# A change to a kernel

A Trainium2 kernel in raw Bass. Each change is traced through the code before it is run; then its result is given, and at the end why.

## The inputs

The reference program's inputs, by name, type and shape:

~~~text
x: float32 [128, 32, 128]
condB_theta: float32 [128]
condB_phi: float32 [128]
itok_B_0_7: int32 [128]
itok_B_0_15: int32 [128]
condB_safetyscore: float32 [128]
L1_cond_Wi: float32 [8, 128, 512]
L1_cond_bi: float32 [8, 512]
L1_cond_Wo: float32 [8, 512, 128]
L1_cond_bo: float32 [8, 128]
L1_cond_gamma: float32 [8, 128]
L1_cond_beta: float32 [8, 128]
L2_cond_down_W: float32 [32, 128]
L2_cond_down_b: float32 [32]
L2_cond_up_W: float32 [128, 32]
L2_cond_up_b: float32 [128]
L2_cond_expert_W: float32 [16, 32, 32]
L2_cond_expert_b: float32 [16, 32]
L2_cond_domain_emb: float32 [16, 32]
L2_cond_ln_gamma: float32 [128]
L2_cond_ln_beta: float32 [128]
L3_cond_U: float32 [128, 32]
L3_cond_V: float32 [128, 32]
L3_cond_safety_bias: float32 [128]
L3_cond_gate_w1: float32 [32, 128]
L3_cond_gate_b1: float32 [32]
L3_cond_gate_w2: float32 [1, 32]
L3_cond_gate_b2: float32 [1]
L3_cond_resp_w: float32 [128, 32]
L3_cond_resp_b: float32 [128]
~~~

## The kernel

This version passes the check below. Parts that the changes do not touch are left out, as marked.

~~~python
import concourse.bass as bass
from concourse import mybir
from contextlib import ExitStack
def cond_seq_program(nc, x, expert1_col, expert1_row, expert2_col, expert2_row, angles, l1_w, l1_vec,
                     dom_w, rows, ln_rows, const_f, tokmask, params, param_at, out):
    f32, bf16, i32 = mybir.dt.float32, mybir.dt.bfloat16, mybir.dt.int32
    ALU, ACT, AX = mybir.AluOpType, mybir.ActivationFunctionType, mybir.AxisListType
    B, S, D = x.shape
    E1 = l1_w.shape[2]
    E3 = 3 * E1
    IC = l1_w.shape[3] // D
    A = param_at["down_wt"][2]
    E2 = dom_w.shape[0]
    R = param_at["gate_w1t"][2]
    Q = 4
    W = (B + E1 * (Q - 1)) // Q
    NSLOT = W * Q
    WP = -(-W // 4) * 4
    NP = 128
    SC = 8
    NX = S // SC
    PS = 3
    NPERM = (S + PS - 1) // PS
    NK = 4
    NY = 4
    GPQ = 4
    NQ = B * S // (NP * GPQ)
    TQ = NP * GPQ
    TWO_PI_HI, TWO_PI_LO = 6.28125, 0.0019353071795864769
    MAGIC = float(3 * 2 ** 22)
    EPS1, EPS2, EPS3 = 1e-12, 1e-5, 1e-8
    KNOB = min(max(1.0, 0.1), 1.0)
# ... lines 33 to 38 left out
    with ctx:
        def sb(name, shape, dt=f32):
            return ctx.enter_context(nc.sbuf_tensor(name, shape, dt))
        def sem(name):
            return ctx.enter_context(nc.semaphore(name))
        cst = sb("cst", [NP, c_n])
        def const(name, p=NP):
            a, b = c_at[name]
            return cst[0:p, a:b]
# ... lines 48 to 51 left out
        def param(name):
            p, a, n = param_at[name]
            return prm[0:p, a:a + n]
# ... lines 55 to 84 left out
        hT = sb("hT", [D, 2, IC * NP])
        bst, mv = sb("bst", [NP, 6]), sb("mv", [NP, 2, 2])
        ve, rstd = sb("ve", [NP, 2]), sb("rstd", [NP, 2])
        yg = sb("yg", [NP, D])
        y1 = sb("y1", [NP, NY, D])
        mhalf = sb("mhalf", [NP, GPQ])
        phalf = sb("phalf", [NP, 1])
        Z, Zp, Zs = sb("Z", [2 * A, 2 * A]), sb("Zp", [2 * A, 2 * A]), sb("Zs", [2 * A, 2 * A])
        gsv = sb("gsv", [2 * A, 8])
        dG = sb("dG", [B, A * A])
# ... lines 95 to 110 left out
        M = sb("M", [D, D])
# ... lines 112 to 123 left out
        bk = [ctx.enter_context(nc.psum_tensor(f"bank{i}", [128, 512], f32)) for i in range(8)]
        names = """ld_const ld_ids ld_ang ld_mask ld_prm ld_wi ld_wo ld_vec ld_rows ld_ids2 ids_f oh1_done oh1r_done oh2r_done
            cnt_done wcount_a wcount_done start_mm start_done end_done ohw_a ohw_done rank_mm rank_done
            base_mm base_done place_done placed_done pl_mm pl_done ew_mm ew_done row_mm row_done bi_mm bi_done
            ang_a ang_b ang_c ang_d ang_e trig_done nst_done rot_a rot_done perm_mm perm_act perm_dve
            wi_staged mm1_done gelu_done mm2_done oh16_done bo24_done bst_done mv_done ve_done rstd_done yg_done y1_done
            half_done junk_done gram_mm z_done piv_done zs_done gpow_done t0_done gadd_done grec_done t_done
            diag_done dpow_done dadd_done drec_done ts_done post_pe post_cp e2f_a e2f_done e2g_done
            dG_done dwd_done dW_zero dW_done bias_mm bias_done eobd_zero zeros_done xp_done x1T_done down_done hid_done
# ... lines 133 to 136 left out
        s = {n: sem(n) for n in names + [f"ld_x{k}" for k in range(NX)]
             + [f"ld_x1_{k}" for k in range(NQ)] + [f"y1_stored_{k}" for k in range(NY)]}
        def after(eng, name, n):
            if not isinstance(n, int) or n > 0:
                eng.wait_ge(s[name], n)
        def ld(eng, dst, src, name):
            eng.dma_start(dst, src).then_inc(s[name], 16)
        x1_dram = nc.dram_tensor("layer1_out", ((B + NSLOT) * S, D), f32, kind="Internal").ap()
        dw_dram = nc.dram_tensor("dw_by_batch", (B, A * A), f32, kind="Internal").ap()
        block = ctx.enter_context(nc.Block())
        H = [[bk[0], bk[1]], [bk[2], bk[3]]]
        OT = [bk[4], bk[5], bk[6]]
        Z3 = [bk[3], bk[5]]
        def expert_regs(eng, name):
            regs = [[eng.alloc_register(f"{name}{k}{j}") for j in range(4)] for k in range(2)]
            def load(w):
                if w % 4 == 0:
                    eng.load(regs[w // 4 % 2], ew_i[0:1, w:w + 4])
            def at(w):
                return eng.snap(regs[w // 4 % 2][w % 4], min_val=0, max_val=E1 - 1)
            return load, at
        SLOTS = W + 4
        POST = A + 1
        def load_x1(eng, first):
            for k in range(NY):
                eng.wait_ge(s[f"y1_stored_{k}"], 16 * len(range(k, W, NY)))
            for i in range(first, NQ, 2):
                ld(eng, x1k[:, i, :].rearrange("p (g d) -> p g d", g=GPQ),
                   x1_dram[TQ * i:TQ * (i + 1)].rearrange("(g p) d -> p g d", p=NP), f"ld_x1_{i}")
        @block.sync
        def _(sp):
# ... lines 168 to 173 left out
            ld(sp, bank[:, 1, :, :], l1_w[:, 1], "ld_wo")
            ld(sp, vec[:, :, :, :], l1_vec.partition_broadcast(NP), "ld_vec")
            ld(sp, e2c_i[:, :], expert2_col, "ld_ids2")
            ld(sp, e2r_i[:, :], expert2_row.partition_broadcast(E2), "ld_ids2")
# ... lines 178 to 196 left out
        def _(pool):
# ... lines 198 to 205 left out
            for w in range(SLOTS):
                if w < A:
                    pool.wait_ge(s["piv_done"], w + 1)
                    pool.tensor_tensor(gsv[:, 0:1], Zp[:, w:w + 1], phalf[0:2 * A, :], ALU.pow)\
                        .then_inc(s["gpow_done"], 1)
                v = w - 3
                if 0 <= v < W:
                    pool.wait_ge(s["y1_done"], v + 1)
                    pool.indirect_dma_start(x1_dram, bass.IndirectOffsetOnAxis(row_i[:, v:v + 1], 0),
                                            y1[:, v % NY, :], None).then_inc(s[f"y1_stored_{v % NY}"], 16)
                v = w - 2
                if 0 <= v < W:
                    p = v % 2
                    pool.wait_ge(s["ve_done"], v + 1)
                    if v >= NY:
                        pool.wait_ge(s[f"y1_stored_{v % NY}"], 16 * (v // NY))
                    pool.tensor_tensor(rstd[:, p:p + 1], ve[:, p:p + 1], mhalf[:, 0:1], ALU.pow)\
                        .then_inc(s["rstd_done"], 1)
                if w == 2:
                    pool.wait_ge(s["e2g_done"], 1)
# ... lines 226 to 233 left out
            for i in range(NQ + 1):
                if i < NQ:
                    p = i % 2
                    pool.wait_ge(s["mv2_done"], i + 1)
                    after(pool, "y2_done", i - 1)
                    pool.tensor_scalar(ln2s[:, p, 0, :], mv2[:, p, :, 1], EPS2, None, ALU.add).then_inc(s["ve2_done"], 1)
                    pool.tensor_scalar(ln2s[:, p, 2, :], mv2[:, p, :, 0], -1.0, None, ALU.mult).then_inc(s["nmean2_done"], 1)
                    pool.wait_ge(s["ve2_done"], i + 1)
                    pool.tensor_tensor(ln2s[:, p, 1, :], ln2s[:, p, 0, :], mhalf[:, :], ALU.pow).then_inc(s["rstd2_done"], 1)
                    pool.wait_ge(s["nmean2_done"], i + 1)
                    pool.wait_ge(s["rstd2_done"], i + 1)
                    pool.tensor_tensor(ln2s[:, p, 3, :], ln2s[:, p, 2, :], ln2s[:, p, 1, :], ALU.mult).then_inc(s["nmr2_done"], 1)
                if i >= 1:
                    k, p = i - 1, (i - 1) % 2
                    pool.wait_ge(s["y2_done"], k + 1)
                    after(pool, "o_done", k - NK + 1)
                    v = x2k[:, k % NK, :].rearrange("p (g d) -> p g d", g=GPQ)
                    pool.tensor_tensor(v, y2[:, p, :].rearrange("p (g d) -> p g d", g=GPQ), g2, ALU.mult).then_inc(s["x2k_a"], 1)
                    pool.wait_ge(s["x2k_a"], k + 1)
                    pool.tensor_tensor(v, v, b2, ALU.add).then_inc(s["x2k_done"], 1)
        quad = xr[:, :, :].rearrange("b s (k r) -> b s k r", r=4)
        quad_in = xb[:, :, :].rearrange("b s (k r) -> b s k r", r=4)
        @block.scalar
        def _(act):
# ... lines 258 to 276 left out
            def stage(w):
                act_load(w)
                e = act_expert(w)
                after(act, "mm1_done", 2 * (w - 1))
                act.activation(wi_st[:, w % 2, :], bank[:, 0, bass.ds(e, 1), :].rearrange("p o n -> p (o n)"), ACT.Copy)\
                   .then_inc(s["wi_staged"], 1)
            for k in range(0, NPERM, 2):
                if k == 8:
                    act.wait_ge(s["bi_mm"], 1)
                    act.activation(biW[:, :, :].rearrange("p c w -> p (c w)"), bk[4][:, 0:IC * W], ACT.Copy)\
                       .then_inc(s["bi_done"], 1)
                if k == 10:
                    act.wait_ge(s["ew_done"], 1)
                    act.wait_ge(s["ld_wi"], 16)
                    stage(0)
                act.wait_ge(s["perm_mm"], k + 1)
                m = min(PS, S - k * PS)
                act.activation(xT[:, :, k * PS:k * PS + m, :],
                               bk[k % 4][:, 0:m * NSLOT].rearrange("p (s w q) -> p w s q", s=m, q=Q), ACT.Copy).then_inc(s["perm_act"], 1)
            def copies(n):
                act.wait_ge(s["post_pe"], n)
                for dst, src in (((tt_s[:, :, :].rearrange("k m r -> k (m r)"), bk[7][0:A, 0:2 * A]),),
                                 ((uo_t[:, :], bk[7][0:A, 0:D]), (ur[:, :], bk[7][0:A, D:D + A]),
                                  (vo[:, :], bk[7][:, D + A:D + 2 * A])),
                                 ((vv[:, :], bk[7][0:A, 0:A]), (p1[:, :], bk[7][0:A, A:A + D])),
                                 ((fm[:, :], bk[7][0:A, 0:D]),),
                                 ((M[:, :], bk[7][:, 0:D]),))[n - 1]:
                    last = act.activation(dst, src, ACT.Copy)
                last.then_inc(s["post_cp"], 1)
            act.wait_ge(s["ld_prm"], 16)
            act.wait_ge(s["bi_done"], 1)
            for w in range(SLOTS):
                if POST + 1 < w <= POST + 6:
                    copies(w - POST - 1)
                if w + 1 < W:
                    stage(w + 1)
                if w < W:
                    after(act, "mm2_done", w - 1)
                    for c in range(IC):
                        if c % 2 == 0:
                            act.wait_ge(s["mm1_done"], 2 * w + c // 2 + 1)
                        act.activation(hT[:, w % 2, c * NP:(c + 1) * NP], H[w % 2][c // 2][:, (c % 2) * NP:(c % 2 + 1) * NP],
                                       ACT.Gelu, bias=biW[:, c, w:w + 1]).then_inc(s["gelu_done"], 1)
                if w == POST + 7:
                    act.activation(saf[:, 1, :], safety, ACT.Tanh, scale=0.5).then_inc(s["saf_a"], 1)
            load_x1(act, 1)
            act.wait_ge(s["hb2_done"], 1)
            def gate_h1(k):
                act.wait_ge(s["h1_mm"], k + 1)
                after(act, "st_mm", k - 1)
                act.activation(h1[:, k % 2, :], bk[7][0:R, 0:GPQ * Q], ACT.Relu, bias=gb1[:, :],
                               scale=1.0 / S).then_inc(s["h1_done"], 1)
            def gate_tanh(k):
                act.wait_ge(s["st_mm"], k + 1)
                after(act, "sig_done", k)
                act.activation(stg[:, 0, :], bk[7][:, 64:64 + GPQ], ACT.Tanh, bias=hb2[:, :], scale=0.5)\
                   .then_inc(s["tanh_done"], 1)
            def x1_T(i):
                act.wait_ge(s["xp_done"], i + 1)
                after(act, "down_done", i - 1)
                act.activation(x1T[:, i % 2, :], bk[6][:, :], ACT.Copy).then_inc(s["x1T_done"], 1)
            def hidden(i):
                act.wait_ge(s["down_done"], i + 1)
                after(act, "eo_mm", i - 1)
                act.activation(hid[:, i % 2, :], bk[0][:, 0:GPQ * S], ACT.Gelu, bias=db4[:, :]).then_inc(s["hid_done"], 1)
            x1_T(0)
            hidden(0)
            x1_T(1)
            for i in range(NQ + 4):
                if 0 <= i - 4:
                    gate_tanh(i - 4)
                if i + 1 < NQ:
                    hidden(i + 1)
                if i + 2 < NQ:
                    x1_T(i + 2)
                if 1 <= i <= NQ:
                    k, p = i - 1, (i - 1) % 2
                    act.wait_ge(s["nmr2_done"], k + 1)
                    act.wait_ge(s["r2_done"], k + 1)
                    after(act, "y2T_done", k - 1)
                    after(act, "x2k_a", k - 1)
                    for g in range(GPQ):
                        last = act.activation(y2[:, p, g * D:(g + 1) * D], r2[:, p, g * D:(g + 1) * D], ACT.Identity,
                                              scale=ln2s[:, p, 1, g:g + 1], bias=ln2s[:, p, 3, g:g + 1])
                    last.then_inc(s["y2_done"], 1)
                if 0 <= i - 2 < NQ:
                    k, p = i - 2, i % 2
                    act.wait_ge(s["y2T_done"], k + 1)
                    after(act, "z_done3", k - 1)
                    after(act, "pool_done", k - 1)
                    act.activation(x2T[:, p, :], bk[4][:, :], ACT.Identity, scale=lnc[:, 0:1], bias=lnc[:, 1:2])\
                       .then_inc(s["x2T_done"], 1)
                if 0 <= i - 3 < NQ:
                    gate_h1(i - 3)
        @block.vector
        def _(dve):
            def split3(k, full, rest, parts):
                dve.tensor_copy(parts[:, 0, :], full).then_inc(s["rsp_a"], 1)
                dve.wait_ge(s["rsp_a"], k + 1)
                dve.tensor_tensor(rest[:, 0, :], full, parts[:, 0, :], ALU.subtract).then_inc(s["rsp_b"], 1)
                dve.wait_ge(s["rsp_b"], k + 1)
                dve.tensor_copy(parts[:, 1, :], rest[:, 0, :]).then_inc(s["rsp_c"], 1)
                dve.wait_ge(s["rsp_c"], k + 1)
                dve.tensor_tensor(rest[:, 1, :], rest[:, 0, :], parts[:, 1, :], ALU.subtract).then_inc(s["rsp_d"], 1)
                dve.wait_ge(s["rsp_d"], k + 1)
                dve.tensor_copy(parts[:, 2, :], rest[:, 1, :]).then_inc(s["rsp_done"], 1)
            dve.wait_ge(s["ld_ang"], 16)
            dve.tensor_scalar(ang[:, 2:4], ang[:, 0:2], 1.0 / (TWO_PI_HI + TWO_PI_LO), MAGIC, ALU.mult, ALU.add)\
               .then_inc(s["ang_a"], 1)
            dve.wait_ge(s["ang_a"], 1)
            dve.tensor_scalar(ang[:, 8:10], ang[:, 2:4], -MAGIC, None, ALU.add).then_inc(s["ang_b"], 1)
            dve.wait_ge(s["ang_b"], 1)
            dve.scalar_tensor_tensor(ang[:, 2:4], ang[:, 8:10], -TWO_PI_HI, ang[:, 0:2], ALU.mult, ALU.add)\
               .then_inc(s["ang_c"], 1)
            dve.wait_ge(s["ang_c"], 1)
            dve.scalar_tensor_tensor(ang[:, 4:6], ang[:, 8:10], -TWO_PI_LO, ang[:, 2:4], ALU.mult, ALU.add)\
               .then_inc(s["ang_d"], 1)
            dve.wait_ge(s["ang_d"], 1)
            dve.scalar_tensor_tensor(ang[:, 2:4], ang[:, 4:6], -1.0, ang[:, 4:6], ALU.mult, ALU.min).then_inc(s["ang_d"], 1)
            dve.wait_ge(s["ang_d"], 2)
            dve.tensor_scalar(ang[:, 6:8], ang[:, 2:4], float(3.14159265358979 / 2), None, ALU.add).then_inc(s["ang_e"], 1)
            dve.wait_ge(s["ld_ids"], 32)
            dve.tensor_copy(e1c[:, :], e1c_i[:, :])
            dve.tensor_copy(e1r[:, :], e1r_i[:, :]).then_inc(s["ids_f"], 1)
            dve.wait_ge(s["ld_const"], 16)
            dve.wait_ge(s["ids_f"], 1)
            dve.tensor_scalar(oh1r[:, :], e1r[:, :], const("part3", E3), None, ALU.is_equal).then_inc(s["oh1r_done"], 1)
            dve.tensor_scalar(oh1[:, :], const("expert"), e1c[:, :], None, ALU.is_equal).then_inc(s["oh1_done"], 1)
            dve.wait_ge(s["oh1r_done"], 1)
            dve.reduce_sum(cnt[:, 0:1], oh1r[:, :], axis=AX.X).then_inc(s["cnt_done"], 1)
            dve.wait_ge(s["cnt_done"], 1)
            dve.tensor_scalar(cnt[:, 3:4], cnt[:, 0:1], 1.0 / Q, (Q - 1) / Q - (Q - 1) / (2 * Q), ALU.mult, ALU.add)\
               .then_inc(s["wcount_a"], 1)
            dve.wait_ge(s["wcount_a"], 1)
            dve.tensor_scalar(cnt[:, 1:2], cnt[:, 3:4], MAGIC, -MAGIC, ALU.add, ALU.add).then_inc(s["wcount_done"], 1)
            dve.wait_ge(s["rank_mm"], 1)
            dve.tensor_tensor_reduce(out=rank[:, 0:E1], in0=bk[5][:, 0:E1], in1=oh1[:, :], scale=1.0, scalar=0.0,
                                     op0=ALU.mult, op1=ALU.add, accum_out=ang[:, 0:1]).then_inc(s["rank_done"], 1)
            dve.wait_ge(s["start_mm"], 1)
            dve.tensor_copy(cnt[:, 2:3], bk[4][0:E3, 500:501])
            dve.tensor_scalar(start4[:, :], bk[4][0:E3, 500:501], float(Q), None, ALU.mult).then_inc(s["start_done"], 1)
            dve.wait_ge(s["start_done"], 1)
            dve.tensor_tensor(cnt[:, 3:4], cnt[:, 2:3], cnt[:, 1:2], ALU.add).then_inc(s["end_done"], 1)
            dve.wait_ge(s["base_mm"], 1)
            dve.wait_ge(s["rank_done"], 1)
            dve.tensor_copy(ang[:, 1:2], bk[6][:, 0:1]).then_inc(s["base_done"], 1)
            dve.wait_ge(s["base_done"], 1)
            dve.tensor_scalar(place[:, :], const("slots"), ang[:, 0:1], ang[:, 1:2], ALU.subtract, ALU.is_equal)\
               .then_inc(s["place_done"], 1)
            dve.wait_ge(s["place_done"], 1)
            dve.scalar_tensor_tensor(placed[:, :], const("slots"), const("fromend"), place[:, :], ALU.add, ALU.mult)\
               .then_inc(s["placed_done"], 1)
            dve.tensor_scalar(ohw[:, 0, :], const("windows", E3), cnt[:, 2:3], None, ALU.is_ge)
            dve.wait_ge(s["end_done"], 1)
            dve.tensor_scalar(ohw[:, 1, :], const("windows", E3), cnt[:, 3:4], None, ALU.is_lt).then_inc(s["ohw_a"], 1)
            dve.wait_ge(s["ohw_a"], 1)
            dve.tensor_tensor(ohw[:, 0, :], ohw[:, 0, :], ohw[:, 1, :], ALU.mult).then_inc(s["ohw_done"], 1)
            dve.wait_ge(s["trig_done"], 1)
            dve.tensor_scalar(ang[:, 6:8], ang[:, 8:10], -1.0, None, ALU.mult).then_inc(s["nst_done"], 1)
            dve.wait_ge(s["nst_done"], 1)
            def perm_copy(k):
                dve.wait_ge(s["perm_mm"], k + 1)
                m = min(PS, S - k * PS)
                dve.tensor_copy(xT[:, :, k * PS:k * PS + m, :],
                                bk[k % 4][:, 0:m * NSLOT].rearrange("p (s w q) -> p w s q", s=m, q=Q)).then_inc(s["perm_dve"], 1)
            for k in range(NX):
                dve.wait_ge(s["rot_a"], k + 1)
                r = slice(k * SC, (k + 1) * SC)
                for o, i_, c in ((0, 1, 8), (1, 0, 6), (2, 3, 9), (3, 2, 7)):
                    last = dve.scalar_tensor_tensor(quad[:, r, :, o], quad_in[:, r, :, i_], ang[:, c:c + 1],
                                                    quad[:, r, :, o], ALU.mult, ALU.add)
                last.then_inc(s["rot_done"], 1)
                if k == 1:
                    dve.wait_ge(s["ew_mm"], 1)
                    dve.tensor_copy(ew_i[:, :], bk[5][0:1, 0:WP]).then_inc(s["ew_done"], 1)
                if k == 3:
                    dve.wait_ge(s["pl_mm"], 1)
                    dve.tensor_copy(pl_row[:, :], bk[6][0:1, 256:256 + NSLOT]).then_inc(s["pl_done"], 1)
            for k in range(1, NPERM, 2):
                perm_copy(k)
                if k == 3:
                    dve.wait_ge(s["gram_mm"], 1)
                    dve.tensor_copy(Z[:, 0:A], bk[7][0:2 * A, 0:A])
                    dve.tensor_copy(Z[:, A:2 * A], const("eye32", 2 * A)).then_inc(s["z_done"], 1)
                if k == 5:
                    dve.tensor_copy(oh16[:, :], ohw[:, 0, :]).then_inc(s["oh16_done"], 1)
                    split3(0, param("l1_bo"), bo_rest, bo3)
                    dve.wait_ge(s["rsp_done"], 1)
                    dve.tensor_scalar(bo24[:, 0, :], bo3[:, 0, :], const("third", E3)[:, 0:1], None, ALU.mult)\
                       .then_inc(s["bo24_done"], 1)
                    for k in (1, 2):
                        dve.wait_ge(s["bo24_done"], k)
                        dve.scalar_tensor_tensor(bo24[:, k, :], bo3[:, k, :], const("third", E3)[:, k:k + 1],
                                                 bo24[:, k - 1, :], ALU.mult, ALU.add).then_inc(s["bo24_done"], 1)
                if k == 9:
                    dve.wait_ge(s["row_mm"], 1)
                    dve.tensor_tensor(row_i[:, :], bk[6][:, 0:W], const("rowbase"), ALU.add)\
                       .then_inc(s["row_done"], 1)
            dve.wait_ge(s["ew_done"], 1)
            dve_load, dve_expert = expert_regs(dve, "dve")
            keep, rot = [0] * A, [(k + 1) % A for k in range(A)]
            def of_expert(w, k):
                return vec[:, bass.ds(dve_expert(w), 1), k, :].rearrange("p o d -> p (o d)")
            for w in range(SLOTS):
                j, v, u = w, w - 2, w - 3
                gs = j < A
                if 0 <= v < W:
                    dve_load(v)
                    dve.wait_ge(s["mm2_done"], v + 1)
                    dve.bn_stats(bst[:, :], OT[v % 3][:, 0:NP]).then_inc(s["bst_done"], 1)
                if gs:
                    dve.wait_ge(s["z_done"], j + 1)
                    dve.stream_shuffle(Zp[:, :], Z[:, :], keep).then_inc(s["piv_done"], 1)
                    dve.stream_shuffle(Zs[:, :], Z[:, :], rot).then_inc(s["zs_done"], 1)
                if 0 <= u < W:
                    dve.wait_ge(s["rstd_done"], u + 1)
                    dve.scalar_tensor_tensor(y1[:, u % NY, :], yg[:, :], rstd[:, u % 2:u % 2 + 1], of_expert(u, 1),
                                             ALU.mult, ALU.add).then_inc(s["y1_done"], 1)
                if gs:
                    dve.wait_ge(s["zs_done"], j + 1)
                    a0 = c_at["lastrow"][0]
                    dve.tensor_tensor(gsv[:, 1:2], Zs[:, j:j + 1], cst[0:2 * A, a0 + j:a0 + j + 1], ALU.mult)\
                       .then_inc(s["t0_done"], 1)
                if 0 <= v < W:
                    dve.wait_ge(s["bst_done"], v + 1)
                    dve.bn_aggr(mv[:, v % 2, :], bst[:, :]).then_inc(s["mv_done"], 1)
                if gs:
                    dve.wait_ge(s["gpow_done"], j + 1)
                    dve.tensor_scalar(gsv[:, 2:3], gsv[:, 0:1], EPS3, None, ALU.add).then_inc(s["gadd_done"], 1)
                if v == 0:
                    dve.wait_ge(s["ld_vec"], 16)
                if 0 <= v < W:
                    dve.wait_ge(s["mv_done"], v + 1)
                    dve.scalar_tensor_tensor(yg[:, :], OT[v % 3][:, 0:NP], mv[:, v % 2, 0:1], of_expert(v, 0),
                                             ALU.subtract, ALU.mult).then_inc(s["yg_done"], 1)
                if gs:
                    dve.wait_ge(s["gadd_done"], j + 1)
                    dve.reciprocal(gsv[:, 3:4], gsv[:, 2:3]).then_inc(s["grec_done"], 1)
                if 0 <= v < W:
                    dve.tensor_scalar(ve[:, v % 2:v % 2 + 1], mv[:, v % 2, 1:2], EPS1, None, ALU.add)\
                       .then_inc(s["ve_done"], 1)
                if gs:
                    dve.wait_ge(s["grec_done"], j + 1)
                    dve.tensor_scalar(gsv[:, 4:5], gsv[:, 1:2], gsv[:, 3:4], gsv[:, 3:4], ALU.mult, ALU.mult)\
                       .then_inc(s["t_done"], 1)
                    dve.wait_ge(s["t_done"], j + 1)
                    dve.scalar_tensor_tensor(Z[:, :], Zp[:, :], gsv[:, 4:5], Zs[:, :], ALU.mult, ALU.add)\
                       .then_inc(s["z_done"], 1)
                if w == 1:
                    dve.wait_ge(s["ld_ids2"], 32)
                    dve.tensor_copy(e2f[:, :], e2c_i[:, :])
                    dve.tensor_copy(e2r[:, :], e2r_i[:, :]).then_inc(s["e2f_a"], 1)
                    dve.wait_ge(s["e2f_a"], 1)
                    dve.tensor_scalar(e2f[:, :], e2f[:, :], 1.0, 0.0, ALU.add, ALU.max)
                    dve.tensor_scalar(e2r[:, :], e2r[:, :], 1.0, 0.0, ALU.add, ALU.max).then_inc(s["e2f_done"], 1)
                    dve.wait_ge(s["e2f_done"], 1)
                    dve.tensor_scalar(e2g_i[:, :], e2f[:, :], float(E2 - 1), None, ALU.min).then_inc(s["e2g_done"], 1)
                    dve.tensor_scalar(oh2r[:, :], e2r[:, :], float(E2 - 1), const("part", E2), ALU.min, ALU.is_equal)\
                       .then_inc(s["oh2r_done"], 1)
                if w == 3:
                    dve.wait_ge(s["bias_mm"], 1)
                    dve.tensor_copy(biasT[:, :], bk[7][:, 64:64 + B // Q]).then_inc(s["bias_done"], 1)
                if w == POST - 1:
                    dve.wait_ge(s["z_done"], A + 1)
                    dve.tensor_tensor_reduce(out=Zp[:, 0:A], in0=Z[:, 0:A], in1=const("eye32", 2 * A), scale=1.0,
                                             scalar=0.0, op0=ALU.mult, op1=ALU.add, accum_out=gsv[:, 5:6])\
                       .then_inc(s["diag_done"], 1)
                if w == POST:
                    dve.wait_ge(s["dpow_done"], 1)
                    dve.tensor_scalar(gsv[:, 7:8], gsv[:, 6:7], EPS3, None, ALU.add).then_inc(s["dadd_done"], 1)
                    dve.wait_ge(s["dadd_done"], 1)
                    dve.reciprocal(gsv[:, 6:7], gsv[:, 7:8]).then_inc(s["drec_done"], 1)
                    dve.wait_ge(s["drec_done"], 1)
                    dve.tensor_scalar(Zs[:, 0:A], Z[:, A:2 * A], gsv[:, 6:7], None, ALU.mult).then_inc(s["ts_done"], 1)
                if w == POST + 1:
                    dve.wait_ge(s["ld_rows"], 16 * 2)
                    split3(1, rrow[:, 2, :], rrow[:, 3:5, :], rsp[:, 0, :, :])
                if w == POST + 2:
                    dve.tensor_tensor(rrow[:, 5, :], rrow[:, 0, :], rrow[:, 1, :], ALU.add).then_inc(s["rrow_a"], 1)
                    dve.wait_ge(s["rrow_a"], 1)
                    split3(2, rrow[:, 5, :], rrow[:, 6:8, :], rsp[:, 1, :, :])
            dve.tensor_scalar(hb2[:, :], gb2[:, :], 0.5, None, ALU.mult).then_inc(s["hb2_done"], 1)
            dve.wait_ge(s["saf_a"], 1)
            dve.tensor_scalar(saf[:, 0, :], saf[:, 1, :], 0.5 * KNOB, 0.5 * KNOB, ALU.mult, ALU.add).then_inc(s["saf_done"], 1)
            dve.wait_ge(s["saf_done"], 1)
            def pool_sum(k):
                p = k % 2
                dve.wait_ge(s["x2T_done"], k + 1)
                after(dve, "h1_mm", k - 1)
                dve.reduce_sum(pooled[:, p, :], x2T[:, p, :].rearrange("p (b s) -> p b s", s=S), axis=AX.X)\
                   .then_inc(s["pool_done"], 1)
            def finish(k):
                p = k % 2
                dve.wait_ge(s["tanh_done"], k + 1)
                dve.tensor_scalar(stg[:, 1, :], stg[:, 0, :], 0.5, 0.5, ALU.mult, ALU.add).then_inc(s["sig_done"], 1)
                dve.wait_ge(s["sig_done"], k + 1)
                dve.tensor_tensor(stt_[:, p, :], stg[:, 1, :], saf[:, 0, GPQ * k:GPQ * (k + 1)], ALU.mult)\
                   .then_inc(s["st_done"], 1)
                dve.wait_ge(s["st_done"], k + 1)
                dve.wait_ge(s["z_done3"], k + 1)
                dve.wait_ge(s["x2k_done"], k + 1)
                after(dve, "out_done", 16 * (k - 1))
                for g in range(GPQ):
                    last = dve.scalar_tensor_tensor(oS[:, p, g, :], Z3[k % 2][:, g * D:(g + 1) * D], stt_[:, p, g:g + 1],
                                                    x2k[:, k % NK, g * D:(g + 1) * D], ALU.mult, ALU.add)
                last.then_inc(s["o_done"], 1)
            dve.wait_ge(s["eobd_zero"], 1)
            for i in range(NQ + 4):
                if i < NQ:
                    dve.wait_ge(s["eo_mm"], i + 1)
                    after(dve, "up_done", i)
                    for q in range(Q):
                        bb = biasT[A * q:A * q + A, GPQ * i:GPQ * (i + 1)].rearrange("p (g o) -> p g o", o=1)\
                            .broadcast_to([A, GPQ, S])
                        last = dve.tensor_tensor(eobd[A * q:A * q + A, :, q, :],
                                                 bk[1][A * q:A * q + A, 0:GPQ * S].rearrange("p (g s) -> p g s", g=GPQ),
                                                 bb, ALU.add)
                    last.then_inc(s["eobd_done"], 1)
                if 0 <= i - 3 < NQ:
                    pool_sum(i - 3)
                if i >= 4:
                    finish(i - 4)
                if i < NQ:
                    p = i % 2
                    dve.wait_ge(s["up_done"], i + 1)
                    dve.wait_ge(s[f"ld_x1_{i}"], 16)
                    after(dve, "y2_done", i - 1)
                    after(dve, "mv2_done", i)
                    dve.tensor_tensor(r2[:, p, :], bk[2][:, :], x1k[:, i, :], ALU.add).then_inc(s["r2_done"], 1)
                    dve.wait_ge(s["r2_done"], i + 1)
                    for g in range(GPQ):
                        dve.bn_stats(bst2[:, g, :], r2[:, p, g * D:(g + 1) * D]).then_inc(s["bst2_done"], 1)
                    after(dve, "nmean2_done", i - 1)
                    for g in range(GPQ):
                        dve.wait_ge(s["bst2_done"], GPQ * i + g + 1)
                        last = dve.bn_aggr(mv2[:, p, g, :], bst2[:, g, :])
                    last.then_inc(s["mv2_done"], 1)
        @block.tensor
        def _(pe):
            mm = pe.matmul
            def keep_warm(n):
                for _ in range(n):
                    mm(bk[2][:, :], zeros[:, 0:NP], zeros[:, :], start=True, stop=True)
            pe.wait_ge(s["zeros_done"], 1)
            keep_warm(3)
            pe.wait_ge(s["oh1_done"], 1)
            mm(bk[5][:, 0:E1], const("before"), oh1[:, :], start=True, stop=True).then_inc(s["rank_mm"], 1)
            pe.wait_ge(s["wcount_done"], 1)
            mm(bk[4][0:E3, 500:501], const("before8", E1), cnt[0:E1, 1:2], start=True, stop=True).then_inc(s["start_mm"], 1)
            pe.wait_ge(s["start_done"], 1)
            mm(bk[6][:, 0:1], oh1r[0:E1, :], start4[0:E1, :], start=True, stop=True).then_inc(s["base_mm"], 1)
            keep_warm(1)
            pe.wait_ge(s["ohw_done"], 1)
            pe.wait_ge(s["rank_done"], 1)
            mm(bk[5][0:1, 0:WP], const("part", E1), ohw[0:E1, 0, :], start=True, stop=True).then_inc(s["ew_mm"], 1)
            keep_warm(1)
            pe.wait_ge(s["place_done"], 1)
            for k in range(NPERM):
                for t in range(k * PS, min(S, (k + 1) * PS)):
                    if t % SC == 0:
                        pe.wait_ge(s["rot_done"], t // SC + 1)
                    if t == k * PS and k >= 4:
                        pe.wait_ge(s["perm_act" if k % 2 == 0 else "perm_dve"], k // 2 - 1)
                    last = mm(bk[k % 4][:, (t - k * PS) * NSLOT:(t - k * PS + 1) * NSLOT], xr[:, t, :], place[:, :],
                              start=True, stop=True)
                last.then_inc(s["perm_mm"], 1)
                if k == 1:
                    pe.wait_ge(s["placed_done"], 1)
                    mm(bk[6][0:1, 256:256 + NSLOT], const("ones"), placed[:, :], start=True, stop=True)\
                        .then_inc(s["pl_mm"], 1)
                if k == 3:
                    pe.wait_ge(s["ld_prm"], 16)
                    for m in range(2):
                        last = mm(bk[7][A * m:A * m + A, 0:A], uv_s[:, m * A:(m + 1) * A], uv_s[:, m * A:(m + 1) * A], start=True, stop=True)
                    last.then_inc(s["gram_mm"], 1)
                    for c in range(IC):
                        last = mm(bk[4][:, c * W:(c + 1) * W], bi_s[:, c * D:(c + 1) * D], ohw[0:E1, 0, 0:W], start=True, stop=True)
                    last.then_inc(s["bi_mm"], 1)
                if k == 7:
                    pe.wait_ge(s["pl_done"], 1)
                    pe.wait_ge(s["ld_mask"], 16)
                    for q in range(Q):
                        last = mm(bk[6][:, 0:W], mask[:, q * NP:(q + 1) * NP],
                                  pl_row[:, :].rearrange("o (w q) -> o w q", q=Q)[:, :, q], start=(q == 0),
                                  stop=(q == Q - 1))
                    last.then_inc(s["row_mm"], 1)
            pe.wait_ge(s["perm_act"], (NPERM + 1) // 2)
            pe.wait_ge(s["perm_dve"], NPERM // 2)
            pe.wait_ge(s["bi_done"], 1)
            pe.wait_ge(s["ew_done"], 1)
            pe.wait_ge(s["oh16_done"], 1)
            pe.wait_ge(s["bo24_done"], 3)
            pe_load, pe_expert = expert_regs(pe, "pe")
            def up_to_tokens(w):
                pe_load(w)
                e = pe_expert(w)
                after(pe, "yg_done", w - 2)
                mm(OT[w % 3][:, 0:NP], oh16[:, w:w + 1].broadcast_to([E3, NP]), bo24[:, 2, :], start=True, stop=False)
                mm(OT[w % 3][:, 0:NP], xT[:, w, :, :].rearrange("p s q -> p (s q)"), ident, start=False, stop=False)
                for c in range(IC):
                    pe.wait_ge(s["gelu_done"], w * IC + c + 1)
                    last = mm(OT[w % 3][:, 0:NP], hT[:, w % 2, c * NP:(c + 1) * NP],
                              bank[:, 1, bass.ds(e, 1), c * D:(c + 1) * D].rearrange("p o d -> p (o d)"),
                              start=False, stop=(c == IC - 1))
                last.then_inc(s["mm2_done"], 1)
            def post(n):
                t7 = bk[7]
                if n == 1:
                    pe.wait_ge(s["ts_done"], 1)
                    last = pe.transpose(t7[0:A, 0:2 * A], Zs[:, 0:A], cst[0:2 * A, 0:2 * A])
                elif n == 2:
                    pe.wait_ge(s["post_cp"], 1)
                    mm(t7[0:A, 0:D], tt_s[:, 0, :], uvt_s[:, 0:D], start=True, stop=True)
                    mm(t7[0:A, D:D + A], uvt_s[:, 0:A], tt_s[:, 0, :], start=True, stop=True)
                    last = mm(t7[:, D + A:D + 2 * A], uvt_s[:, D:2 * D], tt_s[:, 1, :], start=True, stop=True)
                elif n == 3:
                    pe.wait_ge(s["post_cp"], 2)
                    mm(t7[0:A, 0:A], vo[:, :], vo[:, :], start=True, stop=True)
                    last = mm(t7[0:A, A:A + D], ur[:, :], rwt[:, :], start=True, stop=True)
                elif n == 4:
                    pe.wait_ge(s["post_cp"], 3)
                    last = mm(t7[0:A, 0:D], vv[:, :], p1[:, :], start=True, stop=True)
                else:
                    pe.wait_ge(s["post_cp"], 4)
                    last = mm(t7[:, 0:D], uo_t[:, :], fm[:, :], start=True, stop=True)
                last.then_inc(s["post_pe"], 1)
            for w in range(SLOTS):
                if w < W:
                    pe.wait_ge(s["wi_staged"], w + 1)
                    for c in range(IC):
                        if c % 2 == 0:
                            after(pe, "gelu_done", (w - 2) * IC + c + 2)
                        last = mm(H[w % 2][c // 2][:, (c % 2) * NP:(c % 2 + 1) * NP], wi_st[:, w % 2, c * D:(c + 1) * D],
                                  xT[:, w, :, :].rearrange("p s q -> p (s q)"), start=True, stop=True)
                        if c % 2 == 1:
                            last.then_inc(s["mm1_done"], 1)
                if w == 1:
                    pe.wait_ge(s["ld_wo"], 16)
                if 0 <= w - 1 < W:
                    up_to_tokens(w - 1)
                if w == 2:
                    pe.wait_ge(s["oh2r_done"], 1)
                    pe.wait_ge(s["z_done"], 1)
                    for q in range(Q):
                        mm(bk[7][A * q:A * q + A, 64:64 + B // Q], dbt[:, :], oh2r[:, q:B:Q], start=True, stop=False)
                        last = mm(bk[7][A * q:A * q + A, 64:64 + B // Q], det[:, :], oh2r[:, q:B:Q], start=False, stop=True)
# ... lines 723 to 725 left out
            def load_T(i):
                pe.wait_ge(s[f"ld_x1_{i}"], 16)
                after(pe, "x1T_done", i)
                for g in range(GPQ):
                    last = pe.transpose(bk[6][:, g * D:(g + 1) * D], x1k[:, i, g * D:(g + 1) * D], ident)
                last.then_inc(s["xp_done"], 1)
            def down(i):
                pe.wait_ge(s["x1T_done"], i + 1)
                after(pe, "hid_done", i)
                v = x1T[:, i % 2, :].rearrange("p (g q s) -> p g q s", g=GPQ, q=Q)
                for q in range(Q):
                    last = mm(bk[0][A * q:A * q + A, 0:GPQ * S], dwt[:, :], v[:, :, q, :], start=True, stop=True)
                last.then_inc(s["down_done"], 1)
            def expert(i):
                pe.wait_ge(s["hid_done"], i + 1)
                after(pe, "eobd_done", i)
                for g in range(GPQ):
                    last = mm(bk[1][:, g * S:(g + 1) * S], dW[:, GPQ * i + g, :, :].rearrange("p q o -> p (q o)"),
                              hid[:, i % 2, g * S:(g + 1) * S], start=True, stop=True)
                last.then_inc(s["eo_mm"], 1)
            def bias(bank_, k):
                mm(bank_[:, :], ones3[:, :], rb3[:, k, :].rearrange("k (o d) -> k o d", o=1).broadcast_to([3, GPQ, D]),
                   start=True, stop=False)
            def up(i):
                after(pe, "r2_done", i)
                bias(bk[2], 0)
                pe.wait_ge(s["eobd_done"], i + 1)
                for g in range(GPQ):
                    last = mm(bk[2][:, g * D:(g + 1) * D], eobd[:, g, :, :].rearrange("p q s -> p (q s)"), ut4[:, :],
                              start=False, stop=(g == GPQ - 1))
                last.then_inc(s["up_done"], 1)
            def back(i):
                pe.wait_ge(s["y2_done"], i + 1)
                after(pe, "x2T_done", i)
                for g in range(GPQ):
                    last = pe.transpose(bk[4][:, g * D:(g + 1) * D], y2[:, i % 2, g * D:(g + 1) * D], ident)
                last.then_inc(s["y2T_done"], 1)
            def response(i):
                if i == 0:
                    pe.wait_ge(s["post_cp"], 5)
                pe.wait_ge(s["pool_done"], i + 1)
                after(pe, "tanh_done", i)
                mm(bk[7][0:R, 0:GPQ * Q], gw1[:, :], pooled[:, i % 2, :], start=True, stop=True).then_inc(s["h1_mm"], 1)
                after(pe, "o_done", i - 1)
                bias(Z3[i % 2], 1)
                for g in range(GPQ):
                    last = mm(Z3[i % 2][:, g * D:(g + 1) * D], x2T[:, i % 2, g * D:(g + 1) * D], M[:, :], start=False,
                              stop=(g == GPQ - 1))
                last.then_inc(s["z_done3"], 1)
            def strength(i):
                pe.wait_ge(s["h1_done"], i + 1)
                for q in range(Q):
                    last = mm(bk[7][S * q:S * q + S, 64:64 + GPQ], gw2[:, 0:1].broadcast_to([R, S]),
                              h1[:, i % 2, q:GPQ * Q:Q], start=True, stop=True)
                last.then_inc(s["st_mm"], 1)
            pe.wait_ge(s["rb3_done"], 16 * 6)
            pe.wait_ge(s["y1_done"], W)
            keep_warm(5)
            pe.wait_ge(s["dW_done"], 16 * Q)
# ... lines 785 to 802 left out
def kernel(**inputs):
# ... lines 804 to 809 left out
    B, S, D = a["x"].shape
    E1, E2 = a["L1_cond_Wi"].shape[0], a["L2_cond_expert_W"].shape[0]
    A = a["L2_cond_down_W"].shape[0]
    Q = 4
    W = (B + E1 * (Q - 1)) // Q
    NSLOT = W * Q
    p = np.arange(128)
    lastrow = np.where((p[:, None] % A) <= A - 2 - np.arange(A)[None], -1.0, 0.0)
    WP = -(-W // 4) * 4
    tokmask = np.concatenate([-S * (p[None] % Q == q) for q in range(Q)], axis=1).astype(f)
    rowbase = S * (B + Q * np.arange(W)[None] + p[:, None] % Q) + p[:, None] // Q
    const = np.concatenate([
        np.eye(128), (p[:, None] < p[None, :]), np.tile(np.arange(NSLOT), (128, 1)), np.tile(np.arange(E1), (128, 1)),
        p[:, None], lastrow, np.eye(A)[p % A], (p[:, None] < np.arange(3 * E1)[None] % E1),
        p[:, None] % E1, p[:, None] // E1 == np.arange(3)[None],
        np.tile(np.arange(WP), (128, 1)), B - p[:, None], rowbase, np.ones((128, 1))],
# ... lines 826 to 833 left out
    parts = {
        "uv": np.concatenate([a["L3_cond_U"], a["L3_cond_V"]], axis=1),
        "uv_t": np.concatenate([a["L3_cond_U"].T, a["L3_cond_V"].T], axis=1),
        "l1_bi": a["L1_cond_bi"], "l1_bo": np.tile(a["L1_cond_bo"], (3, 1)),
        "down_wt": a["L2_cond_down_W"].T, "down_b4": np.tile(a["L2_cond_down_b"], Q).reshape(Q * A, 1),
        "up_t4": np.tile(a["L2_cond_up_W"].T, (Q, 1)),
# ... lines 840 to 843 left out
        "gate_w2": a["L3_cond_gate_w2"].reshape(-1, 1), "gate_b2": np.tile(a["L3_cond_gate_b2"].reshape(1, 1), (128, 1)),
# ... lines 845 to 865 left out
    for name, v in ins.items():
        v = np.ascontiguousarray(v)
        arrays[f"in_{name}"] = v
        args[name] = nc.dram_tensor(f"in_{name}", v.shape, mybir.dt.from_np(v.dtype), kind="ExternalInput").ap()
    out = nc.dram_tensor("out_0", (B, S, D), mybir.dt.float32, kind="ExternalOutput").ap()
# ... lines 871 to 874 left out
~~~

## The check

Each version is built for the chip and then run in the instruction-level simulator with its race detector on. The run must end, and the outputs must be finite and agree with the reference within bounds. A version can fail by a data race, a semaphore race, a deadlock, NaN or inf, wrong values, a read of memory that it has not written, or a refusal by the build. The simulator fills memory that was never written with NaN and refuses most reads of bytes that still belong to an earlier tile. The race detector takes semaphore waits and drains, with what follows from them, as order. Queue order serves between TensorE's matmuls and transposes, except in the row-tile case below; on another engine it does not order a compute instruction's write after an earlier compute instruction's read, whatever the distance. It also counts as data races, when nothing orders them, two engines on one PSUM bank and 32-partition quadrant, reads included; two matmuls from different row tiles of one tiling mode into one bank and quadrant; and two Pool instructions in which different Q7 cores both read or both write the same 16 partitions, the cores being counted from each operand's start partition. A wait on an engine's compute instruction covers its earlier compute instructions. Most reads of SBUF or PSUM bytes last written under another tensor's name are refused, padding included.

## Change 1, to the kernel above

~~~diff
--- before.py
+++ after.py
@@ -480,18 +480,19 @@
             for w in range(SLOTS):
                 j, v, u = w, w - 2, w - 3
                 gs = j < A
+                if gs:
+                    dve.wait_ge(s["z_done"], j + 1)
+                    dve.stream_shuffle(Zp[:, :], Z[:, :], keep).then_inc(s["piv_done"], 1)
                 if 0 <= v < W:
                     dve_load(v)
                     dve.wait_ge(s["mm2_done"], v + 1)
                     dve.bn_stats(bst[:, :], OT[v % 3][:, 0:NP]).then_inc(s["bst_done"], 1)
-                if gs:
-                    dve.wait_ge(s["z_done"], j + 1)
-                    dve.stream_shuffle(Zp[:, :], Z[:, :], keep).then_inc(s["piv_done"], 1)
-                    dve.stream_shuffle(Zs[:, :], Z[:, :], rot).then_inc(s["zs_done"], 1)
                 if 0 <= u < W:
                     dve.wait_ge(s["rstd_done"], u + 1)
                     dve.scalar_tensor_tensor(y1[:, u % NY, :], yg[:, :], rstd[:, u % 2:u % 2 + 1], of_expert(u, 1),
                                              ALU.mult, ALU.add).then_inc(s["y1_done"], 1)
+                if gs:
+                    dve.stream_shuffle(Zs[:, :], Z[:, :], rot).then_inc(s["zs_done"], 1)
                 if gs:
                     dve.wait_ge(s["zs_done"], j + 1)
                     a0 = c_at["lastrow"][0]
@@ -503,12 +504,6 @@
                 if gs:
                     dve.wait_ge(s["gpow_done"], j + 1)
                     dve.tensor_scalar(gsv[:, 2:3], gsv[:, 0:1], EPS3, None, ALU.add).then_inc(s["gadd_done"], 1)
-                if v == 0:
-                    dve.wait_ge(s["ld_vec"], 16)
-                if 0 <= v < W:
-                    dve.wait_ge(s["mv_done"], v + 1)
-                    dve.scalar_tensor_tensor(yg[:, :], OT[v % 3][:, 0:NP], mv[:, v % 2, 0:1], of_expert(v, 0),
-                                             ALU.subtract, ALU.mult).then_inc(s["yg_done"], 1)
                 if gs:
                     dve.wait_ge(s["gadd_done"], j + 1)
                     dve.reciprocal(gsv[:, 3:4], gsv[:, 2:3]).then_inc(s["grec_done"], 1)
@@ -519,6 +514,13 @@
                     dve.wait_ge(s["grec_done"], j + 1)
                     dve.tensor_scalar(gsv[:, 4:5], gsv[:, 1:2], gsv[:, 3:4], gsv[:, 3:4], ALU.mult, ALU.mult)\
                        .then_inc(s["t_done"], 1)
+                if v == 0:
+                    dve.wait_ge(s["ld_vec"], 16)
+                if 0 <= v < W:
+                    dve.wait_ge(s["mv_done"], v + 1)
+                    dve.scalar_tensor_tensor(yg[:, :], OT[v % 3][:, 0:NP], mv[:, v % 2, 0:1], of_expert(v, 0),
+                                             ALU.subtract, ALU.mult).then_inc(s["yg_done"], 1)
+                if gs:
                     dve.wait_ge(s["t_done"], j + 1)
                     dve.scalar_tensor_tensor(Z[:, :], Zp[:, :], gsv[:, 4:5], Zs[:, :], ALU.mult, ALU.add)\
                        .then_inc(s["z_done"], 1)
~~~

### Trace

1. The hunks in order.
   - Hunk 1 moves the `z_done` wait and the `Zp` shuffle ahead of `bn_stats`. It moves the `Zs` shuffle behind the `y1` instruction.
   - Hunk 2 removes the `yg` block (`ld_vec` wait, `mv_done` wait, `yg` write, `yg_done`) from before `reciprocal`.
   - Hunk 3 puts that block between the `gsv[:, 4:5]` instruction and the `Z` update. The `ve` instruction lies between hunks 2 and 3, so it now precedes the `yg` block.

2. Sizes. `bk[7][A * q:A * q + A` with Q = 4 on 128 partitions gives A = 32, as does `"eye32"` of width A. POST = 33. Vector waits `saf_a`, which Scalar increments only at `w == POST + 7` = 40, so SLOTS = W + 4 must exceed 40 and W is at least 37. Trips w = 32 to W + 1 therefore have `gs` false while `0 <= v < W` holds.

3. Hunk 1, `Zp`. Could the early shuffle overwrite `Zp` under a reader? Its readers are Pool's `pow` of trip j-1 and the `Z` update of trip j-1. The first was awaited by `gpow_done` >= j, the second by `z_done` >= j + 1 directly above. At w = 0, `z_done` >= 1 comes from the gram copy. This closes.

4. Hunk 1, `Zs`. The shuffle has no wait of its own, but the `z_done` wait stands earlier on the same queue. It covers the last `Z` write and the last readers of `Zs`. The `wait_ge(s["zs_done"], j + 1)` before `gsv[:, 1:2]` also covers the earlier `Zp` shuffle, which the `Z` update reads.

5. Deadlock? At w = 5, Pool's `pow` needs `piv_done` >= 6, now issued before anything else in the trip. Pool reaches it after `rstd` of v = 2 (`ve_done` >= 3, Vector trip 4). Vector's `rstd_done` >= 3 is that same `rstd`. PE's `yg_done` w-2 in `up_to_tokens` asks for results several trips older than the `mm2_done` Vector waits on. No cycle appears.

6. The moved `yg` block in a `gs` trip, w = 5, v = 3. It overwrites `yg`, which `y1` of u = 2 reads. `mv_done` >= 4 is an increment of `bn_aggr`, issued after that `y1`, so the wait covers the read. `vec` is first read by this block at v = 0, after `ld_vec`, and by `y1` one trip later. This closes.

7. What did the removed position protect? `ve` reads `mv[:, v % 2, 1:2]`, written by `bn_aggr`. Formerly the `mv_done` wait stood before it. At w = 5, `wait_ge(s["gadd_done"], 6)` waits on an instruction issued after `bn_aggr`, so that read is still ordered. At w = 32, v = 30, the `gs` blocks vanish. Vector waits `bst_done` >= 31, issues `bn_aggr`, then issues `ve` at once. The `mv_done` >= 31 wait follows `ve`. Nothing orders this read after the write, and the Trainium skill's Vector page warns that the DRAIN does not make a same-engine read-after-write safe. This is a read/write race on `mv`.

8. The other order lost is `yg` written by v, then read by `y1` at the next trip. Formerly `yg` preceded `ve`, so `ve_done`, then Pool's `rstd`, then `rstd_done` covered it. Now `ve` precedes `yg`. At w = 5, `z_done` >= 6 belongs to the `Z` update issued after `yg` in trip 4, which closes it. At w = 32, u = 29: `yg` of v = 29 was written in trip 31, and there is no `z_done` wait at the head. `mm2_done` >= 31 depends on `yg_done` >= 28 only, and `rstd_done` >= 30 depends on `ve` of 29, issued before `yg` of 29. `y1` therefore reads `yg` with no ordering wait. The `z_done` >= A + 1 wait at POST - 1 comes at the end of trip 32, after this read.

9. Remaining hazards. `bst` is overwritten after the previous trip's `mv_done` wait, so it closes. `mv` of v is overwritten after `rstd_done` >= v, which implies `ve` of v-1 and with it the earlier `yg` of v-2. Vector's PSUM reads of `OT` are still released to PE by `yg_done`, which follows `bn_stats` of that v.

10. Weighing. Trips 0 to 31 stay ordered through the interleaved Gram waits. From w = 32 that chain ends while windows remain, and the printed lines leave two same-engine read-after-write pairs open: `yg` to `y1` first, then `mv` to `ve`. Both are missing on every schedule, and no deadlock or build refusal precedes them. The forecast is a data race reported on `yg` at trip 32, or on `mv` in the same trip.

Verdict before the run: it fails with a data race (chance of passing: 3 in 100).

### Result

The version failed with a data race.

~~~text
RaceCondition: Single-core race (core 0)
READ(yg) without proper synchronization with prior op WRITE(yg) which is DVE instruction #439, but this READ is only synchronized with DVE instructions through #438.
Prior Instruction I-2786 : DVE TensorScalarPtr out=[dt.float32@yg_set:[[128, 128], [1, 128]]] in=[dt.float32@bank6_set:[[512, 128], [1, 128]], dt.float32@mv_set+2:[[4, 128], [1, 1]], dt.float32@vec_set:R[DVE_tmp_2791][[2048, 128], [1, 128]]] op0=AluOpType.subtract reverse0=False op1=AluOpType.mult reverse1=False apply_transpose=False is_tensor_scalar_addr=False is_scalar_tensor_tensor=True is_tensor_tensor_scan=False negate_second_output=False  update:S[yg_done]++1
Current Instruction I-2800 : DVE TensorScalarPtr out=[dt.float32@y1_set+128:[[512, 128], [1, 128]]] in=[dt.float32@yg_set:[[128, 128], [1, 128]], dt.float32@rstd_set+1:[[2, 128], [1, 1]], dt.float32@vec_set:R[DVE_tmp_2807][[2048, 128], [1, 128]]] op0=AluOpType.mult reverse0=False op1=AluOpType.add reverse1=False apply_transpose=False is_tensor_scalar_addr=False is_scalar_tensor_tensor=True is_tensor_tensor_scan=False negate_second_output=False  update:S[y1_done]++1
~~~

## Trying a fix

Step 8 found it. `y1_set+128`, `rstd_set+1` and `bank6` fit u = 29 at w = 32: READ is I-2800, the prior WRITE is I-2786 (#439), covered only through #438. `y1` needs `yg_done`; step 7's `ve` needs `mv_done`.

~~~diff
--- before.py
+++ after.py
@@ -490,4 +490,5 @@
                 if 0 <= u < W:
                     dve.wait_ge(s["rstd_done"], u + 1)
+                    dve.wait_ge(s["yg_done"], u + 1)
                     dve.scalar_tensor_tensor(y1[:, u % NY, :], yg[:, :], rstd[:, u % 2:u % 2 + 1], of_expert(u, 1),
                                              ALU.mult, ALU.add).then_inc(s["y1_done"], 1)
@@ -509,4 +510,5 @@
                     dve.reciprocal(gsv[:, 3:4], gsv[:, 2:3]).then_inc(s["grec_done"], 1)
                 if 0 <= v < W:
+                    dve.wait_ge(s["mv_done"], v + 1)
                     dve.tensor_scalar(ve[:, v % 2:v % 2 + 1], mv[:, v % 2, 1:2], EPS1, None, ALU.add)\
                        .then_inc(s["ve_done"], 1)
~~~

`y1` of u now waits for the `yg` of u issued one trip earlier, and `ve` of v waits for the `bn_aggr` before it, in every trip. Both counts are reached by instructions already issued on the same queue, so no deadlock arises. No buffer, semaphore or increment changes. The overwrites of `yg`, `mv`, `ve` and `bst` remain covered by printed waits; only an untraced hazard in a left-out part could still fail. Chance of passing: 95 in 100.

The patched version passed the check.

The run confirms that the two waits together satisfy the check; neither was tested alone, and the patched version was not run on a chip. It cures the fault and keeps the change's order of instructions. In trips with `gs` true both waits repeat order that `z_done` and `gadd_done` already gave, and the later `mv_done` wait before `yg` is now redundant. The printed lines show no further place to mend.

## Why change 1 failed

The deciding rule, from the check's text, is that a wait on an engine's compute instruction covers that instruction and its earlier compute instructions, not later ones. The original kernel issued `yg` before `ve`, so `ve_done`, Pool's `rstd` and `rstd_done` carried the order to `y1`; its `mv_done` wait also stood before `ve`.

The Trainium skill's Vector page says DRAIN does not make a same-engine read-after-write safe, yet reports that one intervening op removed the staleness. Here the `Z` update and `bn_stats` intervene, so harm on a chip from the `yg` pair is unclear (not run).

The trace in hindsight. The decisive step was 8, which holds: it named the window, the write's trip, the reader and the semaphore that no longer reaches the write.

Step 10 left open whether `yg` or `mv` is reported; the message settles that for `yg`. The `mv` to `ve` pair of step 7, adjacent from trip 32 on, was not reported, so no run shows it by itself. The patched version does not have it, since `wait_ge(s["mv_done"], v + 1)` again precedes `ve`. Step 5's finding of no cycle fits the patched version's complete run.

To carry over. When a write moves past an instruction whose semaphore carries its order through another engine, recheck the write's reader in every trip, above all in those where interleaved conditional work, here `gs`, does not run. Do the same for any later instruction that relied on a wait inside the moved block.
